# A change to a kernel

A Trainium2 kernel in raw Bass. Each change is traced through the code before it is run; then its result is given, and at the end why.

## The inputs

The reference program's inputs, by name, type and shape:

~~~text
L0_attn_x: float32 [8, 512, 128]
L0_attn_Wq: float32 [128, 128]
L0_attn_Wk: float32 [128, 128]
L0_attn_Wv: float32 [128, 128]
L0_attn_Wo: float32 [128, 128]
L0_attn_bo: float32 [128]
L0_ffn_Wr: float32 [128, 32]
L0_ffn_br: float32 [32]
L0_ffn_Wg_s: float32 [128, 64]
L0_ffn_bg_s: float32 [64]
L0_ffn_Wu_s: float32 [128, 64]
L0_ffn_bu_s: float32 [64]
L0_ffn_Wd_s: float32 [64, 128]
L0_ffn_bd_s: float32 [128]
L0_ffn_Wg: float32 [32, 128, 64]
L0_ffn_bg: float32 [32, 64]
L0_ffn_Wu: float32 [32, 128, 64]
L0_ffn_bu: float32 [32, 64]
L0_ffn_Wd: float32 [32, 64, 128]
L0_ffn_bd: float32 [32, 128]
L1_attn_w_qkv: float32 [128, 384]
L1_attn_w_out: float32 [128, 128]
L1_attn_b_out: float32 [128]
L1_attn_gamma: float32 [128]
L1_attn_beta: float32 [128]
L1_ffn_W1: float32 [8, 128, 512]
L1_ffn_b1: float32 [8, 512]
L1_ffn_W2: float32 [8, 512, 128]
L1_ffn_b2: float32 [8, 128]
L1_ffn_Wr: float32 [128, 8]
L1_ffn_br: float32 [8]
~~~

## The kernel

This version passes the check below. Parts that the changes do not touch are left out, as marked.

~~~python
from contextlib import ExitStack
import itertools
import numpy as np
import concourse.bass as bass
from concourse import mybir
ALU = mybir.AluOpType
ACT = mybir.ActivationFunctionType
AX_X = mybir.AxisListType.X
F32 = mybir.dt.float32
F32R = mybir.dt.float32r
BF16 = mybir.dt.bfloat16
U32 = mybir.dt.uint32
P = 128
D = 128
NB, S = 8, 512
NT = S // P
H, HD = 16, 8
# ... lines 18 to 49 left out
LOAD1 = NW1 * P // (NW1_LOADS * NB)
VC = HD + 1
QUAD = 4
NQ = H // QUAD
NBLK = S // 32
ONE = 1
# ... lines 56 to 76 left out
PREP = {
    "ffn0": ((0, 1, 1, 3, 4, 6, 6, 7), (8, 8, 9, 9, 10, 11, 12, 12, 13, 15, 15)),
    "ffn0 after attn0": ((4, 4, 5, 8, 8, 10, 10, 11), (12, 12, 13, 13, 13, 14, 14, 14, 15, 16, 16)),
# ... lines 80 to 89 left out
LOAD_ORDER = (6, 2, 4, 0, 1, 3, 5, 7)
# ... lines 91 to 93 left out
W1_AT = (5, 8, 11, 14)
W1_BEFORE = (4, 9, 12, 15)
HEADS_AT = (5, 7)
PC = 32
NROW = 3
PRING = 4
NS1 = NQ * NT
NF = 5
NS0 = NQ * NF
AHEAD = 8
NPAIR = 3
NP1 = 2 * NS1
PV_AT = ((-3,), (-2, -1), (), (0, 1), (2,), (3,), (4,), (5,), (6,), (7,), (), (8,), (9,), (10,), (11,), (12,))
ACT_BOTH = (0, 2, 10, 11, 13)
# ... lines 108 to 123 stand in the diff
    def begin(self, visit):
        self.base, self.k = visit * self.per, 0
    def mark(self, ins):
        ins.then_inc(self.sem, 1)
        self.k += 1
        return self.base + self.k
    def end(self):
        assert self.k == self.per, (self.k, self.per)
SLOTS = {"ffn0": NPS, "attn0": NS0, "ffn1": NJ, "attn1": NS1}
BIAS_AT = 10
class AttnMemory:
    def __init__(self, which, alloc, part):
        def sb(name, shape, dt, stack=part):
            return alloc(name, shape, dt, stack)
        self.q_st = sb(which + "_q_st", [P, NQ, S], F32R)
        if which == "attn0":
            self.k_one = sb("k_one", [P, NQ, QUAD, S], F32R)
        else:
            self.k_st = sb(which + "_k_st", [P, NQ, S], F32R)
        self.parts = sb(which + "_parts", [P, 2, 2, S], F32R)
        self.v_tok = sb(which + "_v_tok", [P, NT, NQ, QUAD, HD], F32)
        self.v_st = sb(which + "_v_st", [P, NT, NQ, QUAD, PC], F32)
        self.attn = sb(which + "_attn", [P, NBLK, PC], F32)
        with ExitStack() as shared:
            stack = shared if which == "attn0" else part
            self.o_turn = sb(which + "_o_turn", [P, NBLK, PC], F32, stack)
            self.aT = sb(which + "_aT", [P, S], F32, stack)
        self.aT_hi, self.aT_lo = sb(which + "_aT_hi", [P, S], F32R), sb(which + "_aT_lo", [P, S], F32R)
        if which == "attn0":
            self.rmax = sb("rmax", [P, 2, NT, QUAD], F32)
# ... lines 154 to 157 left out
def build(nc, x_in, w0, w1, wa, biases, bd3, rows, consts, out, scratch, mixed):
    nc.disable_value_cache = True
    ctx = ExitStack()
    with ctx:
        def sb(name, shape, dt, stack=ctx):
            return stack.enter_context(nc.sbuf_tensor(name, shape, dt))
        def sem(name):
            return ctx.enter_context(nc.semaphore(name))
        x = sb("x", [P, NB * NT, D], F32)
        wa_hi, wa_lo = sb("wa_hi", [P, 2, 4, P], F32R), sb("wa_lo", [P, 2, 4, P], F32R)
        bias = sb("bias", [P, NBIAS], F32)
        row = sb("row", [P, 4, D], F32)
# ... lines 170 to 173 left out
        mixed_sb = sb("mixed_sb", [P, S], F32)
        xnT_hi, xnT_lo = sb("xnT_hi", [P, 2, S], F32R), sb("xnT_lo", [P, 2, S], F32R)
# ... lines 176 to 181 left out
        yT = sb("yT", [P, S], F32)
        lgT = sb("lgT", [E0, S], F32)
# ... lines 184 to 198 left out
        with ExitStack() as part:
            mem0 = AttnMemory("attn0", sb, part)
        w1_hi, w1_lo = sb("w1_hi", [P, NW1, P], F32R), sb("w1_lo", [P, NW1, P], F32R)
        with ExitStack() as part:
            prod = sb("prod", [P, 2, S], F32, part)
            hid = sb("hid", [P, NHID, S], F32, part)
            h_hi, h_lo = sb("h_hi", [P, NH0, S], F32R, part), sb("h_lo", [P, NH0, S], F32R, part)
            wb = sb("wb", [P, NWB, S], F32, part)
            with ExitStack() as first_layer:
                gate = sb("gate", [P, S], F32, first_layer)
                hs = sb("hs", [P, S], F32, first_layer)
# ... lines 210 to 212 left out
        with ExitStack() as part:
            probs0 = sb("probs0", [P, NF, 2, S], F32, part)
            mx = sb("mx", [P, NT, P], F32R, part)
        with ExitStack() as part:
            probs = sb("probs", [P, PRING, QUAD, S], F32, part)
        pair = [ctx.enter_context(nc.psum_tensor(f"pair{i}", [P, 2, S], F32)) for i in range(NPAIR)]
        bank6, bank7 = (ctx.enter_context(nc.psum_tensor(f"bank{i}", [P, S], F32)) for i in (6, 7))
        bank = [pair[i // 2][:, i % 2, :] for i in range(2 * NPAIR)] + [bank6, bank7]
# ... lines 221 to 239 left out
        x_done = sem("x_done")
# ... lines 241 to 246 left out
        scr_w, st_in = sem("scratch_written"), [sem(f"stack_in{g}") for g in range(NQ)]
        init0, init1 = Steps(sem("init0_steps"), 3), Steps(sem("init1_steps"), 3)
        s_ready, k_zeroed, mx_zeroed = sem("s_ready"), sem("k_zeroed"), sem("mx_zeroed")
        s_used, neg_max = sem("s_used"), Steps(sem("neg_max_steps"), 2)
        q_ps, q_full = sem("q_ps"), sem("q_full")
        st_ready, p0_full, p0_masked, pv0_done = map(sem, ("st_ready", "p0_full", "p0_masked", "pv0_done"))
# ... lines 253 to 268 left out
        areas = scratch.rearrange("g i h r s -> (g i h r s)").bitcast(F32).rearrange(
            "(n i h r s) -> n i h r s", i=2, h=H, r=PC, s=S)
        stacks, weights = areas[0], areas[1].rearrange("i h r s -> (i h) r s")
        own = slice(I0, 2 * I0)
        w1_hif, w1_lof = (w.rearrange("p a b -> p (a b)") for w in (w1_hi, w1_lo))
        passed = {}
        class Chunk:
            def __init__(self, s, c):
                self.s, self.c, self.kind = s, c, STAGES[s]
                fixed = isinstance(c, int)
                self.first, self.last = fixed and c == 0, fixed and c == NB - 1
# ... lines 280 to 282 left out
                self.mem = {"attn0": mem0, "attn1": mem1}.get(self.kind)
# ... lines 284 to 288 left out
            def G(self):
                return self.s * NB + self.c
            @property
            def g(self):
                return self.stages_before(self.kind) * NB + self.c
            @property
            def gf(self):
                return self.stages_before("ffn") * NB + (self.c if self.kind[:3] == "ffn" else 0)
            @property
            def ga(self):
                return self.stages_before("attn") * NB + self.c
# ... lines 300 to 305 left out
            def before(self):
                if self.first:
                    return Chunk(self.s - 1, NB - 1) if self.s else None
                return Chunk(self.s, self.c - 1)
            def after(self):
                if self.last:
                    return Chunk(self.s + 1, 0) if self.s + 1 < len(STAGES) else None
                return Chunk(self.s, self.c + 1)
# ... lines 314 to 317 left out
        def products(eng, o, w_hi_, w_lo_, v_hi, v_lo, start=True, stop=True, **kw):
# ... lines 319 to 321 left out
        def reader(i, ring, n):
            if i >= ring:
                return i - ring + 1
            return max(r for r in range(n) if r % ring == i) + 1 - n
        def slot_steps(table, who, slot):
            return [step for at, engine, step in table if engine == who and at == slot]
        def prep_table(body_kind, kind, behind=""):
            norm, route = PREP[body_kind + (" after attn0" if body_kind == "ffn0" and behind == "attn0" else "")]
            steps = [(at, *step) for at, step in zip(norm, NORM_STEPS)]
            if kind[:3] == "ffn":
                return steps + [(at, *step) for at, step in zip(route, ROUTE_STEPS)]
            put = [(FIRST_PUT[body_kind], "pool", "put")] if body_kind in FIRST_PUT else []
            steps += [(at, *step) for at, step in zip(QKV_AT[body_kind], QKV_STEPS) if step[1] != "keep" or kind == "attn1"]
            return put + steps
        def run(eng, who, prep, tail_, main, between=None, begin=None):
            def body(s, c):
                ch = Chunk(s, c)
                before, after = ch.before(), ch.after()
                for slot in range(SLOTS[ch.kind]):
                    if before is not None:
                        for step in slot_steps(TAIL[ch.kind, before.kind], who, slot):
                            tail_(eng, step, before)
                    if after is not None:
                        for step in slot_steps(prep_table(ch.kind, after.kind, before.kind if before else ""), who, slot):
                            prep(eng, step, after)
# ... lines 347 to 352 left out
            if begin is not None:
                begin()
            for s in range(len(STAGES)):
                body(s, 0)
                if between is not None:
                    between(s)
                with eng.Fori(1, NB - 1) as c:
                    body(s, c)
                body(s, NB - 1)
            ch = Chunk(len(STAGES) - 1, NB - 1)
# ... lines 363 to 371 left out
        def loaded(blocks):
            return w_lo_done, max(LOAD_ORDER.index(b * P // LOAD) for b in blocks) + 1
        def load_parts(n):
            return {(GATE0 + NP) * P // LOAD: 3, (DOWN0 + NP) * P // LOAD: 5, len(loads) - 1: 1 + QUAD}.get(LOAD_ORDER[n], 1)
# ... lines 376 to 385 left out
        def weight_rows(ch):
            return (hs, slice(0, E0)) if ch.kind == "ffn0" else (lgT, slice(0, E1))
        def weights_in(ch, i):
            uses = NP // NWB * 2 * ch.stages_before("ffn0") * NB + E1 // NWB * ch.stages_before("ffn1") * NB
            mine, each = (NP // NWB, 2) if ch.kind == "ffn0" else (E1 // NWB, 1)
            return wb_in[i % NWB], 16 * (uses + each * (mine * ch.c + i // NWB + 1))
        def row_of(i):
            return row[:, i, :].unsqueeze(1).broadcast_to([P, NT, D])
        def stacks_in(ch):
            return 32 * (ch.ga + 1) + 48 * (ch.g + 1 if ch.causal else NB)
        def filled(ch, use):
            what, n = use
            if what == "k":
                return p0_full, ch.g * NS0 + n + 1
            if what == "max":
                return q_full, NQ * ch.g + max_quad(n) + 1
# ... lines 402 to 417 stand in the diff
                eng.wait_ge(ln_steps.sem, ch.G * 13 + 13)
                after_attn = ch.first and ch.s and STAGES[ch.s - 1][:4] == "attn"
                if ch.kind[:4] == "attn" and not ch.first or after_attn:
                    eng.wait_ge(v_ready, ch.stages_before("attn") * NB if after_attn else ch.ga)
                    if ch.kind == "attn0" and ch.before().first:
                        eng.wait_ge(x_done, ONE + ch.G - 1)
                    else:
                        eng.wait_ge(x_done, ONE + ch.G - 2)
                elif not ch.very_first:
                    eng.wait_ge(wT_ready, ch.gf if ch.kind[:3] == "ffn" else ch.stages_before("ffn") * NB)
                    if not ch.first and ch.before().first and ch.s and STAGES[ch.s - 1][:4] == "attn":
                        eng.wait_ge(x_done, ONE + ch.G - 1)
                for t in range(NT):
                    ins = eng.transpose(bank7[:, t * P:(t + 1) * P], xn[:, t, :], ident[:, :])
                ins.then_inc(xnT_ps, 1)
            if step == "logits":
# ... lines 434 to 436 left out
                if ch.s == FIRST1 and ch.first:
                    eng.wait_ge(w1_lo_done, ONE + 1)
                products(eng, bank7[:, :], w_hi_[:, blk, :], w_lo_[:, blk, :],
                         xnT_hi[:, ch.half, :], xnT_lo[:, ch.half, :]).then_inc(lgT_ps, 1)
            if step == "lg":
                eng.wait_ge(lgT_ready, ch.gf + 1)
                settle(eng)
                for t in range(NT):
                    ins = eng.transpose(bank7[:, t * ne:(t + 1) * ne], lgT[0:ne, t * P:(t + 1) * P], ident[0:ne, 0:ne])
                ins.then_inc(lg_ps, 1)
            if step == "wT":
                st = top0 if ch.kind == "ffn0" else top1
                eng.wait_ge(st.sem, ch.g * st.per + st.per)
                if ch.first and ch.s and STAGES[ch.s - 1] == "attn1":
                    eng.wait_ge(tail.sem, 13 * (NB - 2) + 1)
                for t in range(NT):
                    ins = eng.transpose(bank7[0:ne, t * P:(t + 1) * P], wgt[:, t, 0:ne], ident[:, :])
                ins.then_inc(wT_ps, 1)
# ... lines 455 to 458 left out
            if step in ("k", "v"):
                eng.wait_ge(lo_cut, 2 * ch.ga + "qkv".index(step))
            if step in ("q", "k"):
                i = "qk".index(step)
                products(eng, bank7[:, :], wa_hi[:, ch.layer, i, :], wa_lo[:, ch.layer, i, :],
                         xnT_hi[:, ch.half, :], xnT_lo[:, ch.half, :]).then_inc(proj_ps, 1)
            if step == "v":
                for t in range(NT):
                    ts = slice(t * P, (t + 1) * P)
                    ins = products(eng, bank7[:, ts], xnT_hi[:, ch.half, ts], xnT_lo[:, ch.half, ts],
                                   wa_hi[:, ch.layer, 2, :], wa_lo[:, ch.layer, 2, :])
                ins.then_inc(proj_ps, 1)
        def down0(eng, ch, p):
# ... lines 472 to 477 left out
            ins = products(eng, bank[5][:, :], w0_hi[:, DOWN0 + unit_of(p), :], w0_lo[:, DOWN0 + unit_of(p), :],
                           h_hi[:, p % NH0, :], h_lo[:, p % NH0, :], start=(p == 0), stop=(p == NPS - 1))
            ins.then_inc(h_used, 1)
# ... lines 481 to 488 left out
                if j == 0 and ch.s == FIRST1 and ch.first:
                    eng.wait_ge(yT_ready, ch.gf)
            ybank = bank[5 if e % 2 == 0 else 3]
            products(eng, ybank[:, :], w1_hi[:, DOWN1 + j, :], w1_lo[:, DOWN1 + j, :], h_hi[:, j % NH1, :], h_lo[:, j % NH1, :],
                     start=(j % HC == 0), stop=(j % HC == HC - 1)).then_inc(h1_used, 1)
        def pv0(eng, ch, quad, part):
            if part == 0:
                eng.wait_ge(v_put, NQ * ch.ga + quad + 1)
            if part == 0 and quad % 2 == 0 and not ch.first:
                eng.wait_ge(o_turned, 2 * ch.ga + quad // 2)
            elif part == 0 and quad == 2:
                eng.wait_ge(o_turned, 2 * ch.ga + 1)
            eng.wait_ge(p0_masked, ch.g * NS0 + quad * NF + (2, 4, 5)[part])
# ... lines 502 to 508 stand in the diff
                                     stop=(quad % 2 == 1 and kb == 2), skip_group_check=True)
            ins.then_inc(pv0_done, 1)
        def taken_wait(ch, m):
            who, back = taken_by(m % NP1), 0 if m >= 0 else 1
            return p1_ready[who], ROUND + (ch.g - back) * taken(NP1, who) + taken(m % NP1 + 1, who)
        def pv1(eng, ch, n):
            quad, kb, i = n // NT, n % NT, ch.g * NS1 + n
            if kb == 0:
                eng.wait_ge(v_put, NQ * ch.ga + quad + 1)
            if n == 0 and ch.first:
                eng.wait_ge(x_done, ONE + ch.s * NB)
            if kb == 0 and quad % 2 == 0:
                eng.wait_ge(o_turned, 2 * ch.ga + quad // 2)
            for h in range(2):
                eng.wait_ge(*taken_wait(ch, 2 * n + h))
            for j in range(QUAD):
                ins = eng.matmul(bank6[PC * j:PC * (j + 1), :], mem1.v_st[:, kb, quad, j, :],
                                 probs[:, n % PRING, j, :], start=(n % 8 == 0), stop=(n % 8 == 7))
            ins.then_inc(pv1_done, 1)
        def pe_tail(eng, step, ch):
            mem = ch.mem
            if step in DOWNS:
                if ch.kind == "ffn0":
                    down0(eng, ch, NPS - LAG + DOWNS.index(step))
                else:
                    down1(eng, ch, NJ - LAG + DOWNS.index(step))
            if step == "y_tok":
# ... lines 536 to 539 left out
                eng.wait_ge(x_done, ONE + ch.G)
                if ch.s == FIRST1 - 1 and ch.last or ch.s == FIRST1 and ch.first:
                    eng.wait_ge(b2_folded, 1)
                for t in range(NT):
                    ins = eng.transpose(bank6[:, t * P:(t + 1) * P], yT[:, t * P:(t + 1) * P], ident[:, :])
                ins.then_inc(y_tok, 1)
# ... lines 546 to 548 left out
            if step == "pv_2":
                pv0(eng, ch, NQ - 1, 2)
            if step == "proj":
                eng.wait_ge(aT_lo_ready, ch.ga + 1)
                if ch.kind == "attn1" and isinstance(ch.c, int) and ch.c == NB - 2:
                    eng.wait_ge(aff_ready, ch.gf + 1)
                elif ch.last or ch.causal and isinstance(ch.c, int) and ch.c == NB - 2:
                    eng.wait_ge(wT_ready, ch.gf + 1)
                    eng.wait_ge(x_done, ONE + ch.G)
                else:
                    eng.wait_ge(v_ready, ch.ga + 3)
                for t in range(NT):
                    ts = slice(t * P, (t + 1) * P)
                    ins = products(eng, bank7[:, ts], mem.aT_hi[:, ts], mem.aT_lo[:, ts],
                                   wa_hi[:, ch.layer, WO, :], wa_lo[:, ch.layer, WO, :])
                ins.then_inc(o_ps, 1)
# ... lines 565 to 576 left out
        def pe_ffn1(eng, ch, j):
            if j == 0 and ch.s == FIRST1 and ch.first:
                eng.wait_ge(w1_lo_done, ONE + NW1_LOADS * NB)
                eng.wait_ge(x_done, ONE + ch.G - 1)
                for e in range(E1):
                    shifted = range(e * HC + 1, (e + 1) * HC, 2)
                    for i, (k, w) in enumerate(itertools.product(shifted, (w1_hi, w1_lo))):
                        ins = eng.matmul(bank6[:, e:e + 1], w[:, DOWN1 + k, :].bitcast(F32), bias[:, B1 + k:B1 + k + 1],
                                         start=(i == 0), stop=(i == HC - 1))
                ins.then_inc(b2_ps, 1)
                eng.wait_ge(silu_ready, ROUND + ch.gf * NPS)
                eng.wait_ge(prod_ready, ROUND + ch.gf * NPS)
                eng.wait_ge(hid_ready, ROUND + ch.gf * NPS)
            behind = reader(j, NU, NJ) - 1
            eng.wait_ge(lo1v_ready if behind % 2 else hid1_ready, ROUND + ch.g * (NJ // 2) + behind // 2 + 1)
            products(eng, unit_bank(j)[:, :], w1_hi[:, UP1 + j, :], w1_lo[:, UP1 + j, :],
# ... lines 593 to 611 stand in the diff
                else:
                    o = pair[b][:, half, (384, 384, 256, 256)[fill]:S]
                    if fill > 1:
                        o = o.rearrange("p (t s) -> p t s", s=P)
# ... lines 616 to 632 stand in the diff
            for t in range(NT):
                ins = eng.matmul(pair[b][:, 0, t * P:(t + 1) * P], mx[:, t, :], ident_r[:, :], start=False, stop=True, skip_group_check=True)
            ins.then_inc(q_ps, 1)
        def pe_attn0(eng, ch, n):
            quad, fill = n // NF, n % NF
            if n == 0 and ch.first:
                eng.wait_ge(silu_ready, ROUND + ch.gf * NPS)
                eng.wait_ge(prod_ready, ROUND + ch.gf * NPS)
                eng.wait_ge(hid_ready, ROUND + ch.gf * NPS)
                eng.wait_ge(yT_ready, ch.gf)
                for i, (what, m) in enumerate(AHEAD_USES):
                    behind = [u for u in AHEAD_USES[:i] if ring(u) == ring((what, m))]
# ... lines 645 to 671 stand in the diff
                eng.wait_ge(st_in[quad], stacks_in(ch))
            if n == 0 and ch.first:
                eng.wait_ge(ze_ready, ROUND + ch.stages_before("ffn1") * NB * E1)
            for h in range(2):
                m = 2 * n + h
                if m >= NPAIR or not ch.first:
                    eng.wait_ge(*taken_wait(ch, m - NPAIR if m >= NPAIR else max(k for k in range(NP1) if k % NPAIR == m) - NP1))
                for j in range(2):
                    rows_ = slice(PC * (2 * h + j), PC * (2 * h + j) + NROW * HD)
                    ins = eng.matmul(pair[m % NPAIR][:, j, :], mem1.k_st[rows_, quad, kb * P:(kb + 1) * P], mem1.q_st[rows_, quad, :],
                                     start=True, stop=True)
                ins.then_inc(s1_ps, 1)
            for m in PV_AT[n]:
                if m >= 0:
                    pv1(eng, ch, m)
                elif not ch.first:
                    pv1(eng, ch.before(), m + NS1)
        def act_prep(eng, step, ch):
            ne, br = (E0, BR0) if ch.kind == "ffn0" else (E1, BR1)
            if step == "hi":
                eng.wait_ge(xnT_ps, ONE + ch.G + 1)
# ... lines 693 to 706 left out
            if step == "wT_out":
                eng.wait_ge(wT_ps, ch.gf + 1)
                dst, rows_ = weight_rows(ch)
                if ch.very_first:
                    eng.wait_ge(hs_zeroed, 1)
                elif ch.kind == "ffn0":
                    eng.wait_ge(lo_ready, ROUND + (ch.g - 1) * NPS + 1)
                    eng.wait_ge(w_out, 16 * ch.gf)
                eng.activation(dst[rows_, :], bank7[0:ne, :], ACT.Copy).then_inc(wT_ready, 1)
            if step in ("q_hi", "k_hi"):
                i = "qk".index(step[0])
                eng.wait_ge(proj_ps, 3 * ch.ga + i + 1)
                eng.activation(ch.mem.parts[:, i, 0, :], bank7[:, :], ACT.Copy, scale=SCALE if i == 0 else 1.0).then_inc(hi_cut, 1)
            if step == "v_out":
                eng.wait_ge(proj_ps, 3 * ch.ga + 3)
                eng.wait_ge(v_put, NQ * ch.ga)
# ... lines 723 to 735 left out
        def act_ffn0(eng, ch, p):
# ... lines 737 to 750 left out
            if ch.s == FIRST1 - 1 and p in W1_AT:
                i = W1_AT.index(p)
# ... lines 753 to 761 left out
                i, half = j // 2, NJ // 2
                eng.wait_ge(u1_ready, ch.g * NJ + j + 1)
                eng.wait_ge(lo1p_ready, ROUND + ch.g * half + reader(i, NHID, half))
                eng.activation(hid[:, i % NHID, :], unit_bank(j)[:, :], ACT.Relu, bias=bias[:, B1 + j:B1 + j + 1]).then_inc(hid1_ready, 1)
                if j == 0 and ch.s == FIRST1 and ch.first:
                    eng.wait_ge(h_used, ROUND + ch.gf * NPS)
                eng.wait_ge(hid1_ready, ROUND + ch.g * half + i + 1)
                eng.wait_ge(h1_used, ROUND + ch.g * NJ + reader(j, NH1, NJ))
                eng.activation(h_hi[:, j % NH1, :], hid[:, i % NHID, :], ACT.Copy).then_inc(hi1a_ready, 1)
        def rows_to_stack(eng, ch, quad, b):
            eng.wait_ge(q_ps, NQ * ch.g + quad + 1)
            eng.activation(mem0.q_st[:, quad, :], pair[b][:, 0, :], ACT.Copy).then_inc(q_full, 1)
        def act_attn0(eng, ch, n):
            quad, fill = n // NF, n % NF
# ... lines 776 to 787 stand in the diff
                eng.wait_ge(x_done, ONE + ch.s * NB)
            eng.wait_ge(pv1_done, ROUND + i - PRING + 1)
            for m in (2 * n, 2 * n + 1):
                if taken_by(m) == "act":
                    eng.wait_ge(s1_ps, ch.g * NP1 + m + 1)
                    eng.activation(probs[:, n % PRING, 2 * (m % 2):2 * (m % 2) + 2, :], pair[m % NPAIR][:, :, :], ACT.Relu).then_inc(
                        p1_ready["act"], 1)
        def dve_prep(eng, step, ch):
            if step == "ln_a":
                st = ln_steps
                st.begin(ch.G)
                if ch.s:
                    eng.wait_ge(x_done, ONE + ch.G - NB + 1)
                elif ch.very_first:
                    eng.wait_ge(x_in_sem, 16)
                elif ch.before().first:
# ... lines 804 to 814 left out
            if step in ("xn_a", "xn_b"):
                st = ln_steps
                eng.wait_ge(rstd_ready, ch.G + 1)
                eng.wait_ge(xnT_ps, ONE + ch.G)
                before = ch.before()
                if before is not None and before.kind == "attn1":
                    eng.wait_ge(kept, before.g + 1)
# ... lines 822 to 968 left out
        def take_half(eng, ch, half):
            mem, n = ch.mem, 2 * ch.ga + half
            if ch.causal:
                eng.wait_ge(pv0_done, 3 * (NQ * ch.g + 2 * half + 2))
# ... lines 973 to 977 left out
            if ch.causal and half:
                eng.wait_ge(x_done, ONE + ch.G)
# ... lines 980 to 1004 left out
        def maximum(eng, ch, f, b):
            quad, fill, m = f // NF, f % NF, mem0
            k = ch.g * NS0 + f + 1
            q = m.rmax[:, quad % 2, :, :]
            src = pair[b]
            eng.wait_ge(s_ready, k)
            heads = slice(0, QUAD) if fill == NF - 1 else slice(2 * Q_FILLS[fill][0], 2 * Q_FILLS[fill][0] + 2)
            if fill == NF - 1:
                eng.tensor_reduce(q[:, 1, :].rearrange("p (h b) -> p b h", b=2), src[:, :, :].rearrange("p b (h s) -> p b h s", h=2),
                                  AX_X, ALU.max).then_inc(s_used, 1)
            elif len(Q_FILLS[fill][1]) == 1:
                eng.tensor_reduce(q[:, 3, heads], src[:, :, :], AX_X, ALU.max).then_inc(s_used, 1)
            else:
                eng.tensor_reduce(q[:, 2, heads], src[:, :, 0:384], AX_X, ALU.max)
                eng.tensor_reduce(q[:, 0, heads], src[:, :, 384:S], AX_X, ALU.max).then_inc(s_used, 1)
            if fill == NF - 1:
                st = neg_max
                st.begin(NQ * ch.g + quad)
                eng.wait_ge(s_used, k)
                eng.wait_ge(mx_zeroed, 1)
                if quad or not ch.first:
                    eng.wait_ge(q_ps, NQ * ch.g + quad)
                mx_hi, mx_lo = (mx[:, :, :].rearrange("p t (h r) -> p t h r", r=PC)[:, :, :, NROW * HD + i] for i in range(2))
# ... lines 1028 to 1031 left out
        def dve_attn0(eng, ch, n):
            if n == 0 and ch.first:
                for f in range(AHEAD):
                    maximum(eng, ch, f, ring(("q", f - AHEAD)))
                    if f == 0:
                        eng.memset(mx[:, :, :].bitcast(F32), 0.0).then_inc(mx_zeroed, 1)
            f = n + AHEAD
            if f < NS0:
                maximum(eng, ch, f, ring(("q", n)))
            elif not ch.last:
                maximum(eng, ch.after(), f - NS0, ring(("q", n)))
            if n == HALF_AT["attn0"]:
                take_half(eng, ch, 0)
        def dve_attn1(eng, ch, n):
# ... lines 1046 to 1049 left out
            for m in (2 * n, 2 * n + 1):
                if taken_by(m) == "dve":
                    eng.wait_ge(s1_ps, ch.g * NP1 + m + 1)
                    eng.tensor_scalar(probs[:, n % PRING, 2 * (m % 2):2 * (m % 2) + 2, :], pair[m % NPAIR][:, :, :], 0.0, None,
                                      ALU.max).then_inc(p1_ready["dve"], 1)
        def dve_tail(eng, step, ch):
            if step == "combine":
                combine(eng, ch, E1 - 1)
            if step == "x_up":
                eng.wait_ge(y_tok, ch.gf + 1)
                settle(eng)
                eng.scalar_tensor_tensor(xs_of(ch), bank6[:, :].rearrange("p (t d) -> p t d", d=D), 0.5, xs_of(ch),
                                         ALU.mult, ALU.add).then_inc(x_done, 1)
# ... lines 1063 to 1071 left out
            if step == "res" and ch.causal:
                eng.wait_ge(o_ps, ch.ga + 1)
                eng.wait_ge(x_biased, ch.ga + 1)
                eng.tensor_tensor(xs_of(ch), ob, xs_of(ch), ALU.add).then_inc(x_done, 1)
# ... lines 1076 to 1098 left out
        def pool_prep(eng, step, ch):
# ... lines 1100 to 1102 left out
            if step == "keep":
                eng.wait_ge(ln_steps.sem, ch.G * 13 + 13)
                if not ch.first:
                    eng.wait_ge(x_done, ONE + ch.G - 1)
                eng.tensor_tensor(attn1_xk[:, ch.parity, :, :], xn[:, :, :], row_of(1), ALU.add).then_inc(kept, 1)
            if step == "put":
                for quad in range(NQ):
                    put_values(eng, ch, quad)
        def pool_tail(eng, step, ch):
# ... lines 1112 to 1114 left out
            if step == "y_add":
# ... lines 1116 to 1120 left out
                eng.tensor_tensor(xs_of(ch), xs_of(ch), xk, ALU.add).then_inc(x_done, 1)
        def put_values(eng, ch, quad):
            if ch is None or ch.kind[:4] != "attn":
# ... lines 1124 to 1129 left out
            if not ch.first and ch.causal:
                eng.wait_ge(pv0_done, 3 * (NQ * (ch.g - 1) + quad + 1))
            elif not ch.first:
                eng.wait_ge(pv1_done, ROUND + (ch.g - 1) * NS1 + (quad + 1) * NT)
            settle(eng)
            at = VC * (quad % 2)
            eng.tensor_copy(ch.mem.v_st[:, :, quad, :, at:at + HD], ch.mem.v_tok[:, :, quad, :, :]).then_inc(v_put, 1)
        def pool_attn(eng, ch, slot):
# ... lines 1138 to 1141 left out
            if slot in put_at[:-1]:
                put_values(eng, ch.after(), put_at.index(slot))
            if slot == put_at[-1] and not ch.first:
                put_values(eng, ch, NQ - 1)
            if ch.causal:
                mask(eng, ch, slot)
        def mask(eng, ch, n):
            fill = n % NF
            eng.wait_ge(p0_full, ch.g * NS0 + n + 1)
            settle(eng)
            if fill < NF - 1:
                tile = probs0[:, fill, :, 0:P if fill < 2 else 2 * P]
            else:
                tile = probs0[:, fill, :, :].rearrange("p b (k s) -> p (b k) s", s=2 * P)[:, :, 0:P]
            eng.affine_select(tile, tile, pattern=[[0, 2 if fill < 2 else 4], [1, P]], compare_op=ALU.is_ge, fill=0.0,
                              base=0, channel_multiplier=-1).then_inc(p0_masked, 1)
        def pool_main(eng, ch, slot):
            if ch.kind == "ffn0":
                p = slot
                if ch.s == 0 and ch.first and p < H:
# ... lines 1162 to 1165 left out
                    eng.memset(mem0.k_one[:, i // QUAD, i % QUAD, :].bitcast(F32), 0.0).then_inc(k_zeroed, 1)
                if ch.s == FIRST1 - 1 and p in W1_AT:
                    i = W1_AT.index(p)
# ... lines 1169 to 1174 left out
            elif ch.kind == "ffn1":
# ... lines 1176 to 1182 left out
        def write_stacks(eng, ch):
            if not ch.first or not ch.causal:
                eng.wait_ge(st_in[NQ - 1], stacks_in(ch) - (80 if ch.causal else 32))
            for i in range(2):
                for part in range(2):
                    eng.wait_ge(lo_cut if part else hi_cut, 2 * ch.ga + i + 1)
                    rows_ = [r for r in range(NROW) if (r == (1 if i == 0 else 2)) == (part == 1)]
                    for r in rows_:
                        eng.dma_start(stacks[i, :, r * HD:(r + 1) * HD, :],
                                      ch.mem.parts[:, i, part, :].bitcast(F32)).then_inc(scr_w, 16)
        def read_stacks(eng, ch, g):
            if g == 0:
                eng.wait_ge(scr_w, 32 + (ch.ga + 1) * 2 * NROW * 16)
            if not ch.first and ch.causal:
                eng.wait_ge(st_ready, (ch.g - 1) * NS0 + (g + 1) * NF)
            elif not ch.first:
# ... lines 1199 to 1201 left out
            q_src, k_src = (stacks[i, g * QUAD:(g + 1) * QUAD, :, :] for i in range(2))
            eng.dma_start(ch.mem.q_st[:, g, :].bitcast(F32), q_src.rearrange("h r s -> (h r) s")).then_inc(st_in[g], 16)
            if ch.causal:
                for j in range(QUAD):
                    eng.dma_start(mem0.k_one[PC * j:PC * (j + 1), g, j, :].bitcast(F32), k_src[j]).then_inc(st_in[g], 16)
            else:
                eng.dma_start(mem1.k_st[:, g, :].bitcast(F32), k_src.rearrange("h r s -> (h r) s")).then_inc(st_in[g], 16)
        def heads_out(eng, ch):
            eng.wait_ge(aT_ready, ch.ga + 1)
            settle(eng)
            heads = mixed[bass.ds(ch.ga, 1), :, :].rearrange("g (a j d) s -> g j a d s", j=QUAD, d=HD)[0]
            for j in range(QUAD):
                eng.dma_start(heads[j], ch.mem.aT[PC * j:PC * (j + 1), :]).then_inc(perm_out, 16)
# ... lines 1215 to 1221 left out
        def store_weights(eng, ch):
            ne = E0 if ch.kind == "ffn0" else E1
            src, rows_ = weight_rows(ch)
            eng.wait_ge(wT_ready, ch.gf + 1)
            settle(eng)
            eng.dma_start(weights[bass.ds(ch.gf, 1), 0:ne, :].rearrange("g e s -> (g e) s"), src[rows_, :]).then_inc(w_out, 16)
        def spread(eng, ch, i):
            if i == 0:
                eng.wait_ge(w_out, 16 * (ch.gf + 1))
            before = ch.before()
# ... lines 1232 to 1236 left out
            elif before is not None and before.kind == "ffn0":
                eng.wait_ge(prod_ready, ROUND + before.g * NPS + NP - NWB + i + 2)
            elif before is not None and before.kind == "attn1":
                eng.wait_ge(pv1_done, ROUND + NB * NS1)
            elif before is not None and before.kind == "ffn1":
                eng.wait_ge(ze_ready, ROUND + before.g * E1 + E1 - NWB + i + 1)
# ... lines 1243 to 1245 left out
            for k, e in enumerate(experts):
                src = weights[bass.ds(ch.gf, 1), e:e + 1, :].rearrange("g e s -> (g e) s").broadcast_to([n, S])
                eng.dma_start(wb[n * k:n * (k + 1), i % NWB, :], src).then_inc(weights_in(ch, i)[0], 16)
        def w1_piece(eng, ch, i):
            eng.wait_ge(w1_lo_done, ONE + NW1_LOADS * ch.c + i)
            eng.dma_start(stage_w1[:, :], w1[:, bass.ds((NW1_LOADS * ch.c + i) * LOAD1, LOAD1)]).then_inc(w1_in, 16)
        def dma_body(eng, s, c):
            ch = Chunk(s, c)
            before, after = ch.before(), ch.after()
            if ch.kind == "ffn0":
                for p in range(NWB, NP):
                    if s == FIRST1 - 1 and p in W1_BEFORE:
                        w1_piece(eng, ch, W1_BEFORE.index(p))
                    spread(eng, ch, p)
                    if ch.first and before is not None and before.kind == "attn0":
                        if p == HEADS_AT[0]:
                            heads_out(eng, before)
                        if p == HEADS_AT[1]:
                            heads_back(eng, before)
# ... lines 1265 to 1267 left out
            if ch.kind == "attn0":
                if not ch.last:
                    write_stacks(eng, after)
                    read_stacks(eng, after, 0)
                if before.kind == "attn0":
                    heads_out(eng, before)
                if not ch.last:
                    read_stacks(eng, after, 1)
                if before.kind == "attn0":
                    heads_back(eng, before)
                if not ch.last:
                    for g in range(2, NQ):
                        read_stacks(eng, after, g)
            if ch.kind != "attn0" and after is not None and after.kind[:4] == "attn":
                write_stacks(eng, after)
                for g in range(NQ):
                    read_stacks(eng, after, g)
            if after is not None and after.kind[:3] == "ffn":
                store_weights(eng, after)
                for i in range(NWB):
                    spread(eng, after, i)
        block = ctx.enter_context(nc.Block())
        @block.sync
        def _(eng):
            def load(n):
# ... lines 1293 to 1295 left out
                at, packed = stage_w[:, n % 4, :], LOAD_ORDER[n]
                if packed == (GATE0 + NP) * P // LOAD:
                    assert (GATE0 + NP) * P % LOAD == 0
                    eng.dma_start(at[:, 0:I0], src[:, 0:I0]).then_inc(w_in[n % 4], 16)
                    eng.dma_start(at[:, I0:P], w0[:, (UP0 + NP) * P:(UP0 + NP) * P + I0]).then_inc(w_in[n % 4], 16)
                    eng.dma_start(at[:, P:cols], src[:, P:cols]).then_inc(w_in[n % 4], 16)
                elif packed == (DOWN0 + NP) * P // LOAD:
                    a = (DOWN0 + NP) * P % LOAD
                    eng.dma_start(at[:, 0:a], src[:, 0:a]).then_inc(w_in[n % 4], 16)
                    eng.dma_start(at[:, a + P:cols], src[:, a + P:cols]).then_inc(w_in[n % 4], 16)
                    eng.dma_start(at[0:E0, a:a + P], bd3[0:E0, :]).then_inc(w_in[n % 4], 16)
                    eng.dma_start(at[E0:I0, a:a + P], src[I0 + E0:P, a:a + P]).then_inc(w_in[n % 4], 16)
                    eng.dma_start(at[own, a:a + P], src[0:I0, a:a + P]).then_inc(w_in[n % 4], 16)
                elif n < len(loads) - 1:
                    eng.dma_start(stage_w[:, n % 4, 0:cols], src).then_inc(w_in[n % 4], 16)
                else:
                    eng.dma_start(stage_w[:, n % 4, 0:cols - P], src[:, 0:cols - P]).then_inc(w_in[n % 4], 16)
                    by_strip = src[:, cols - P:cols].rearrange("(g j d) n -> j g d n", j=QUAD, d=HD)
                    for j in range(QUAD):
                        eng.dma_start(stage_w[PC * j:PC * (j + 1), n % 4, cols - P:cols], by_strip[j]).then_inc(w_in[n % 4], 16)
# ... lines 1316 to 1323 left out
            eng.dma_start(x[:, NT:NB * NT, :], x_in[:, NT:NB * NT, :]).then_inc(x_in_sem, 16)
# ... lines 1325 to 1333 left out
            for i, src in enumerate((mixed_sb, mem0.aT)):
                eng.dma_start(stacks[i, :, NROW * HD:PC, :], src[:, :]).then_inc(scr_w, 16)
            for s in range(len(STAGES)):
                dma_body(eng, s, 0)
                with eng.Fori(1, NB - 1) as c:
                    dma_body(eng, s, c)
                dma_body(eng, s, NB - 1)
            s = len(STAGES) - 1
            with eng.Fori(0, NB) as c:
                eng.wait_ge(x_done, ONE + s * NB + c + 1)
                eng.dma_start(out[:, bass.ds(c * NT, NT), :], x[:, bass.ds(c * NT, NT), :]).then_inc(out_sem, 16)
            eng.wait_ge(out_sem, 16 * NB)
        @block.gpsimd
        def _(eng):
# ... lines 1348 to 1351 left out
            eng.memset(mem0.aT[:, :], 1.0).then_inc(zeroed, 1)
# ... lines 1353 to 1358 left out
        def _(eng):
# ... lines 1360 to 1364 left out
            def main(eng, ch, slot):
# ... lines 1366 to 1369 left out
                elif ch.kind == "ffn1":
                    act_ffn1(eng, ch, slot)
                elif ch.kind == "attn1":
# ... lines 1373 to 1377 left out
        def _(eng):
            for counts in (x_done, w1_lo_done):
                eng.sem_inc(counts, ONE)
# ... lines 1381 to 1389 left out
            def ones(s):
                if s + 1 < len(STAGES) and STAGES[s + 1] == "attn1":
                    eng.wait_ge(x_done, ONE + s * NB)
# ... lines 1393 to 1398 left out
                if s + 1 < len(STAGES) and STAGES[s + 1] == "attn0":
                    st = init0
                    st.begin(0)
                    v = st.mark(eng.memset(mem0.v_st[:, :, :, :, :], 0.0))
                    eng.wait_ge(st.sem, v)
                    values_ones(st, mem0)
                    st.end()
            def values_ones(st, mem):
                for half in range(2):
                    at = VC * half + HD
                    st.mark(eng.memset(mem.v_st[:, :, half:NQ:2, :, at:at + 1], 1.0))
            def main(eng, ch, slot):
# ... lines 1411 to 1414 left out
                elif ch.kind == "ffn1":
                    dve_ffn1(eng, ch, slot)
                elif ch.kind == "attn1":
# ... lines 1418 to 1422 left out
        def _(eng):
            for counts in (xnT_ps,):
                eng.sem_inc(counts, ONE)
# ... lines 1426 to 1428 left out
            def main(eng, ch, slot):
                if ch.kind == "ffn0":
                    pe_ffn0(eng, ch, slot)
                elif ch.kind == "ffn1":
                    pe_ffn1(eng, ch, slot)
                elif ch.kind == "attn1":
# ... lines 1435 to 1438 left out
def _layout(i):
# ... lines 1440 to 1461 left out
    for j in range(QUAD):
        for c in range(2 * VC):
            consts[32 * j + c, C_OSEL + j * VC + c % VC] = 1
    for part in range(NPART):
        for e in range(E0):
            at = C_SEL0 + e * I0
            consts[part * E0 + e, at:at + I0] = 1
        for e in range(E1):
            consts[part * E1 + e, C_SEL1 + e * P:C_SEL1 + (e + 1) * P] = 1
    x = f["L0_attn_x"].reshape(NB * NT, P, D).transpose(1, 0, 2)
# ... lines 1472 to 1488 left out
~~~

## The check

Each version is built for the chip and then run in the instruction-level simulator with its race detector on. The run must end, and the outputs must be finite and agree with the reference within bounds. A version can fail by a data race, a semaphore race, a deadlock, NaN or inf, wrong values, a read of memory that it has not written, or a refusal by the build. The simulator fills memory that was never written with NaN and refuses most reads of bytes that still belong to an earlier tile.

## Change 1, to the kernel above

~~~diff
--- before.py
+++ after.py
@@ -108,16 +108,16 @@
 HALF_AT = {"attn0": 13, "attn1": 10}
 PUT_AT = {"attn0": (11, 13, 18, 3), "attn1": (9, 10, 15, 2)}
 Q_FILLS = ((0, ((3, 0),)), (1, ((3, 0),)), (0, ((2, 0), (0, 384))), (1, ((2, 0), (0, 384))), (None, ((1, 0),)))
-K_FILLS = ((0, ((0, 0),)), (1, ((0, 0),)), (0, ((1, P), (3, 0))), (1, ((1, P), (3, 0))), (None, ((2, 0),)))
+K_FILLS = ((0, ((0, 0),)), (1, ((0, 0),)), (1, ((1, P), (3, 0))), (0, ((1, P), (3, 0))), (None, ((2, 0),)))
 LOAD = 1024
-MAX_AT = (4, 9, 14, 19)
-USES = tuple(u for n in range(NS0) for u in (("q", n),) + ((("max", n),) if n in MAX_AT else ()) + (("k", n),))
-AHEAD_USES = tuple((what, n - NS0) for what, n in USES if n >= NS0 - AHEAD and what != "k" and (what, n) != ("max", MAX_AT[-2]))
+MAX_AT = (3, 8, 13, 18)
+QUERY_USES = tuple(u for n in range(NS0) for u in (("q", n),) + ((("max", n),) if n in MAX_AT else ()))
+AHEAD_USES = tuple((what, n - NS0) for what, n in QUERY_USES if n >= NS0 - AHEAD and (what, n) != ("max", MAX_AT[-2]))
 def max_quad(n):
-    return (n + 1) // NF
+    return (n + 2) // NF
 def ring(use):
     what, n = use
-    return (USES.index((what, n % NS0)) - (len(USES) if n < 0 else 0)) % NPAIR
+    return 2 if what == "k" else QUERY_USES.index((what, n % NS0)) % 2
 class Steps:
     def __init__(self, sem, per):
         self.sem, self.per = sem, per
@@ -402,16 +402,21 @@
             return s_used, ch.g * NS0 + n + AHEAD + 1
         def in_chunk(ch, use):
             return use[0] == "k" or not ch.last or use[1] < (NS0 - AHEAD if use[0] == "q" else MAX_AT[-1])
-        def last_reader(ch, use):
-            k = USES.index(use)
-            for b in range(k - 1, -1, -1):
-                if b % NPAIR == k % NPAIR and in_chunk(ch, USES[b]):
-                    return filled(ch, USES[b])
+        def wait_pair(eng, ch, use):
+            what, n = use
+            if what == "k":
+                if n:
+                    eng.wait_ge(*filled(ch, ("k", n - 1)))
+                elif not ch.first:
+                    eng.wait_ge(*filled(ch.before(), ("k", NS0 - 1)))
+                return
+            for other in reversed(QUERY_USES[:QUERY_USES.index(use)]):
+                if ring(other) == ring(use) and in_chunk(ch, other):
+                    return eng.wait_ge(*filled(ch, other))
             if ch.first:
-                what, n = max((u for u in AHEAD_USES if ring(u) == k % NPAIR), key=AHEAD_USES.index)
-                return (s_used, n + AHEAD + 1) if what == "q" else (q_full, 1)
-            b = max(b for b in range(len(USES)) if b % NPAIR == k % NPAIR)
-            return filled(ch.before(), USES[b])
+                what, n = [u for u in AHEAD_USES if ring(u) == ring(use)][-1]
+                return eng.wait_ge(*((s_used, n + AHEAD + 1) if what == "q" else (q_full, 1)))
+            eng.wait_ge(*filled(ch.before(), [u for u in QUERY_USES if ring(u) == ring(use)][-1]))
         def pe_prep(eng, step, ch):
             w_hi_, w_lo_, blk, ne = (w0_hi, w0_lo, WR0, E0) if ch.kind == "ffn0" else (w1_hi, w1_lo, WR1, E1)
             if step == "turn":
@@ -502,7 +507,7 @@
             for kb in ((0,), (1, 3), (2,))[part]:
                 q0 = kb * P
                 for j in range(QUAD):
-                    fill = (j // 2, 2 + j // 2, 4)[part]
+                    fill = [heads_in(K_FILLS, f) for f in range(NF)].index(heads_in(K_FILLS, 0 if j < 2 else 1), 2 * part) if part < 2 else 4
                     at = (0, P if kb == 1 else 0, 256 * (j // 2))[part]
                     ins = eng.matmul(bank6[PC * j:PC * (j + 1), q0:S], mem0.v_st[:, kb, quad, j, :],
                                      probs0[:, fill, j % 2, at:at + S - q0], start=(quad % 2 == 0 and kb == 0),
@@ -593,19 +598,25 @@
                      xnT_hi[:, ch.half, :], xnT_lo[:, ch.half, :]).then_inc(u1_ready, 1)
             if j >= LAG:
                 down1(eng, ch, j - LAG)
-        def heads_in(fill):
-            which = Q_FILLS[fill][0]
-            return range(QUAD) if which is None else (2 * which, 2 * which + 1)
-        def scores_by_query(eng, ch, f, b):
-            quad, fill = f // NF, f % NF
-            if fill == 0:
-                eng.wait_ge(st_in[quad], stacks_in(ch))
-            for j in heads_in(fill):
-                at0 = 256 * (j // 2) if fill == NF - 1 else 0
-                for i, (qt, at) in enumerate(Q_FILLS[fill][1]):
-                    w, at = (qt + 1) * P, at + at0
-                    eng.matmul(pair[b][:, j % 2, at:at + w], mem0.q_st[:, quad, qt * P:(qt + 1) * P],
-                               mem0.k_one[:, quad, j, 0:w], start=(i == 0 and at0 == 0), stop=True, skip_group_check=True)
+        def heads_in(fills, fill):
+            which = fills[fill][0]
+            return range(QUAD) if which is None else range(2 * which, 2 * which + 2)
+        def strip(j):
+            return slice(PC * j, PC * (j + 1))
+        def query_scores(eng, quad, fill, j, b):
+            at0 = 256 * (j // 2) if fill == NF - 1 else 0
+            for i, (qt, at) in enumerate(Q_FILLS[fill][1]):
+                w, at = (qt + 1) * P, at + at0
+                eng.matmul(pair[b][:, j % 2, at:at + w], mem0.q_st[strip(j), quad, qt * P:(qt + 1) * P],
+                           mem0.k_one[strip(j), quad, j, 0:w], start=(i == 0 and at0 == 0), stop=True, skip_group_check=True)
+        def key_scores(eng, quad, fill, j, b):
+            at0 = 256 * (j // 2) if fill == NF - 1 else 0
+            for i, (kb, at) in enumerate(K_FILLS[fill][1]):
+                w, at = S - kb * P, at + at0
+                ins = eng.matmul(pair[b][:, j % 2, at:at + w], mem0.k_one[strip(j), quad, j, kb * P:(kb + 1) * P],
+                                 mem0.q_st[strip(j), quad, kb * P:S], start=(i == 0 and at0 == 0), stop=True, skip_group_check=True)
+            return ins
+        def mask_queries(eng, fill, b):
             for half in range(2):
                 if fill == NF - 1:
                     o = pair[b][:, half, :].rearrange("p (h s) -> p h s", h=2)[:, :, P:2 * P]
@@ -616,17 +627,13 @@
                 ins = eng.matmul(o, identb, neg if fill < 2 else neg.unsqueeze(1).broadcast_to([P, 2, P]),
                                  start=False, stop=True, skip_group_check=True)
             ins.then_inc(s_ready, 1)
-        def scores_by_key(eng, ch, f, b):
+        def query_fill(eng, ch, f, b):
             quad, fill = f // NF, f % NF
             if fill == 0:
-                eng.wait_ge(q_full, NQ * ch.g + quad + 1)
-            for j in heads_in(fill):
-                at0 = 256 * (j // 2) if fill == NF - 1 else 0
-                for i, (kb, at) in enumerate(K_FILLS[fill][1]):
-                    w, at = S - kb * P, at + at0
-                    ins = eng.matmul(pair[b][:, j % 2, at:at + w], mem0.k_one[:, quad, j, kb * P:(kb + 1) * P],
-                                     mem0.q_st[:, quad, kb * P:S], start=(i == 0 and at0 == 0), stop=True, skip_group_check=True)
-            ins.then_inc(st_ready, 1)
+                eng.wait_ge(st_in[quad], stacks_in(ch))
+            for j in heads_in(Q_FILLS, fill):
+                query_scores(eng, quad, fill, j, b)
+            mask_queries(eng, fill, b)
         def maxima_to_rows(eng, ch, quad, b):
             eng.wait_ge(neg_max.sem, 2 * (NQ * ch.g + quad + 1))
             eng.matmul(pair[b][:, 0, :], ident_r[:, :], mem0.q_st[:, quad, :], start=True, stop=False, skip_group_check=True)
@@ -645,27 +652,42 @@
                     if behind:
                         eng.wait_ge(s_used if behind[-1][0] == "q" else q_full, behind[-1][1] + AHEAD + 1 if behind[-1][0] == "q" else 1)
                     if what == "q":
-                        scores_by_query(eng, ch, m + AHEAD, ring((what, m)))
+                        query_fill(eng, ch, m + AHEAD, ring((what, m)))
                     else:
                         maxima_to_rows(eng, ch, 0, ring((what, m)))
             f, owner = n + AHEAD, ch
             if f >= NS0:
                 f, owner = f - NS0, None if ch.last else ch.after()
+            if n == NF - 1 and ch.first:
+                eng.wait_ge(x_done, ONE + ch.s * NB)
+            if fill == 0:
+                eng.wait_ge(q_full, NQ * ch.g + quad + 1)
+            wait_pair(eng, ch, ("k", n))
+            keys = list(heads_in(K_FILLS, fill))
             if owner is not None:
-                eng.wait_ge(*last_reader(ch, ("q", n)))
-                scores_by_query(eng, owner, f, ring(("q", n)))
-            if n in MAX_AT and in_chunk(ch, ("max", n)):
-                eng.wait_ge(*last_reader(ch, ("max", n)))
-                maxima_to_rows(eng, ch if max_quad(n) < NQ else ch.after(), max_quad(n) % NQ, ring(("max", n)))
+                if f % NF == 0:
+                    eng.wait_ge(st_in[f // NF], stacks_in(owner))
+                wait_pair(eng, ch, ("q", n))
+                queries = list(heads_in(Q_FILLS, f % NF))
+                beside = [j for j in keys if j not in queries[:2]][:2]
+                for j in queries[:2]:
+                    query_scores(eng, f // NF, f % NF, j, ring(("q", n)))
+                keys = beside + [j for j in keys if j not in beside]
+            for j in keys:
+                ins = key_scores(eng, quad, fill, j, ring(("k", n)))
+            ins.then_inc(st_ready, 1)
+            if owner is not None:
+                for j in queries[2:]:
+                    query_scores(eng, f // NF, f % NF, j, ring(("q", n)))
+                mask_queries(eng, f % NF, ring(("q", n)))
             if quad and fill == 1:
                 pv0(eng, ch, quad - 1, 2)
-            if n == NF - 1 and ch.first:
-                eng.wait_ge(x_done, ONE + ch.s * NB)
-            eng.wait_ge(*last_reader(ch, ("k", n)))
-            scores_by_key(eng, ch, n, ring(("k", n)))
             if fill == NF - 1:
                 pv0(eng, ch, quad, 0)
                 pv0(eng, ch, quad, 1)
+            if n in MAX_AT and in_chunk(ch, ("max", n)):
+                wait_pair(eng, ch, ("max", n))
+                maxima_to_rows(eng, ch if max_quad(n) < NQ else ch.after(), max_quad(n) % NQ, ring(("max", n)))
         def pe_attn1(eng, ch, n):
             quad, kb, i = n // NT, n % NT, ch.g * NS1 + n
             if kb == 0:
@@ -776,12 +798,12 @@
             if n == 0 and ch.first:
                 rows_to_stack(eng, ch, 0, ring(("max", MAX_AT[-1] - NS0)))
                 eng.wait_ge(x_done, ONE + ch.s * NB)
-            if n in MAX_AT and in_chunk(ch, ("max", n)):
-                rows_to_stack(eng, ch if max_quad(n) < NQ else ch.after(), max_quad(n) % NQ, ring(("max", n)))
             if quad or not ch.first:
                 eng.wait_ge(pv0_done, 3 * (NQ * ch.g + quad - 1) + 1 + fill // 2)
             eng.wait_ge(st_ready, ch.g * NS0 + n + 1)
             eng.activation(probs0[:, fill, :, :], pair[ring(("k", n))][:, :, :], ACT.Exp).then_inc(p0_full, 1)
+            if n in MAX_AT and in_chunk(ch, ("max", n)):
+                rows_to_stack(eng, ch if max_quad(n) < NQ else ch.after(), max_quad(n) % NQ, ring(("max", n)))
         def act_attn1(eng, ch, n):
             i = ch.g * NS1 + n
             if n == 0 and ch.first:
~~~

### Trace

1. Hunks in order.
 - K_FILLS swaps the head pairs of fills 2 and 3. MAX_AT becomes (3, 8, 13, 18). QUERY_USES replaces USES. `ring` gives key fills pair 2, while query and max uses alternate on pairs 0 and 1.
 - `last_reader` becomes `wait_pair` (semaphores p0_full, s_used, q_full).
 - `pv0` finds its probs0 fill by searching K_FILLS.
 - The score matmuls now contract 32 partitions, `strip(j)`, instead of 128. They are split into `query_scores`, `key_scores` and `mask_queries`.
 - `pe_attn0` interleaves query and key heads, reorders `keys`, and moves the max to the slot's end.
 - `act_attn0` moves `rows_to_stack` after the Exp.

2. Are the new operands legal and equal in value? `mem0.k_one[strip(j), quad, j, ...]` and `mem0.q_st[strip(j), quad, ...]` both start at partition 32j with 32 rows, which is a legal row group. `read_stacks` writes `k_one[PC * j:PC * (j + 1), g, j, :]` and all 128 rows of `q_st[:, g, :]`. `k_one` was zeroed outside strip j, so dropping the other 96 rows leaves the sum unchanged. The names `strip` and `heads_in(fills, fill)` are defined in `build` before any call. This closes.

3. Does `pv0` pick the right fill? The head ranges of K_FILLS are [0-1], [2-3], [2-3], [0-1], [0-3]. For part 0, j<2 gives index 0 and j≥2 gives 1. For part 1, searching from 2, j<2 gives 3 and j≥2 gives 2. That matches the swap. Part 1 waits for p0_masked at quad*NF+4, which covers both fills, and fill 4 is fixed for part 2.

4. Ring of the query uses. The order is q0 q1 q2 q3 max3 q4 ... q8 max8 ... max18 q19, 24 entries, so parity carries over chunks. For q4 (index 5) `wait_pair` finds q3 (index 3): s_used for f=11. For max3 (index 4) it finds q2. For q5 (index 6) it finds max3: q_full NQ*g+2, raised by ACT in slot 3. In the prefill, q12 to q19 without max13 have pairs 0,1,1,0,1,0,1,1 with max18 on 0. The repeated pair is handled by `behind[-1]`. The DVE `maximum` uses the same `ring` values.

5. Can slots wait in a circle? At n=3, `max_quad(3)` = 1, needing neg_max of quad 1, hence s_ready up to f=9, issued at n=1. At n=5 the keys need q_full for quad 1, which ACT raises after the Exp of n=3; that Exp needs st_ready 4, raised earlier in slot 3. In the last chunk queries stop at n=12, max13 belongs to quad 3 and is kept, and max18 is dropped by `in_chunk`. The counts rise in order, and no cycle appears.

6. Is pair 2 free for keys? ("k", n) waits for p0_full of n-1, so the Exp has read the pair. At n=0 of a first chunk the waits on silu_ready, prod_ready, hid_ready and yT_ready are still in front. The x_done wait at n=4 now precedes both score streams of that slot, and still the first `pv0` of the chunk. This closes too.

7. Does the new order of heads respect the accumulate flags? `key_scores` has `start=(i == 0 and at0 == 0)` with `at0 = 256 * (j // 2) if fill == NF - 1 else 0`. In fill 4, heads 0 and 1 start their banks, while heads 2 and 3 have start=False at columns 256 to 511. In the Trainium skill's PSUM page, a matmul with the first flag clears the written bits of the whole 2 KiB bank in the quadrants it writes, and one without the flag adds wherever the bit is set. So heads 0 and 1 must come before heads 2 and 3 in fill 4.

8. Run n=4 of the first chunk.
 - fill=4 and keys=[0,1,2,3]. f=12 and f%NF=2, where Q_FILLS[2] has which=0, so queries=[0,1].
 - `beside = [j for j in keys if j not in queries[:2]][:2]` gives [2,3].
 - `keys = beside + [j for j in keys if j not in beside]` gives [2,3,0,1].
 - The query matmuls go to pair 0 or 1 and do not touch pair 2's bits.

9. State of pair 2 at that point. n=3 is K_FILLS[3] = (0, ((1, P), (3, 0))). In each bank, j%2, it writes 128 to 511 with start, then 0 to 127 without. All 512 columns over 128 partitions therefore have the bit set, and the Exp's read does not clear bits.

10. The matmuls of n=4. Key head 2 writes pair 2 bank 0 at 256 to 511 with start=False. The bits are set, so it adds to head 0's kb=1 scores for queries 256 to 511. Key head 3 does the same in bank 1. Then head 0 has start=True at 0 to 255: it clears the bank's bits, not the data, and overwrites its own columns only. The Exp of slot 4 reads the whole pair, so heads 2 and 3 of key block 2 get exp(new + old) rather than exp(new).

11. Does anything repair or hide it? `wait_pair` only orders accesses. `mask` zeroes the non-causal elements of probs0 only. `pv0` part 2 uses fill 4 at `256 * (j // 2)`, exactly the damaged half for j=2 and 3. The ones column of v_st normalises by a sum including these wrong weights, but blocks 0, 1 and 3 are unaffected, so the ratio is wrong.

12. How often? For n=4, 9, 14 and 19, f%5=2 always, so the bad order occurs in every chunk with a next query owner. Only n=14 and n=19 of a last chunk have owner None and keep [0,1,2,3]. Correctness therefore breaks for most heads 2 and 3 of the quads.

13. Are the values finite? Key scores carry minus the row maximum from `maxima_to_rows`. Both addends are about at most 0 on causal entries, because the stale kb=1 columns at queries 256 and up are causal. The exponent shrinks, and non-causal entries are replaced afterwards. NaN is not expected.

14. Query fills: is the same trap there? Fill 4 of queries comes at f%5=4, where queries[:2] are heads 0 and 1, with heads 2 and 3 later, and `mask_queries` last. Starts come first, so the query side is sound. It is only the key reordering that breaks.

15. Row tiles. In the prefill, `query_fill` for fill 4 issues heads 0, 1, 2, 3 back to back. Heads 0 and 2 use different row groups and one bank. The Trainium skill's PSUM page says that different row tiles must not write one bank at the same time. In the owner-present slots a matmul on the same strip is interposed. Matmuls are stated to complete in program order, and whether the simulator reports this overlap is not shown, so it remains a possible earlier race.

16. Weighing. The stale accumulation in fill 4 follows from the printed flags on every schedule, with no wait able to change it. The row-tile bank conflict is possible but depends on the detector. The forecast is finite but wrong attention outputs.

Verdict before the run: it gives wrong values (chance of passing: 4 in 100).

### Result

The version failed with a data race.

~~~text
PsumBankConflict: PSUM bank conflict (core 0): PE WRITE(pair1) and the earlier PE WRITE(pair1) both use PSUM bank 2, partitions 0-31, and nothing orders them: the earlier instruction is PE instruction #1391 and engine PE is only synchronized with PE instructions through #1384. PSUM collision: two Tensor Engine matmuls from different row tiles (stationary operands at SBUF partitions 0 and 64, tiling mode 32x128) write the same PSUM bank quadrant (partitions 0-127 and 0-127) without ordering. The PE array runs different row tiles of one tiling mode concurrently; on trn2 this is NRT error 1004 (PSUM_COLLISION) at 4 or more fp32 columns per matmul and silently wrong sums at 1-2 columns.
Prior Instruction I-15913 :  PE Matmult wait:S[s_used]>=3 out=[dt.float32@pair1_set:[[1024, 128], [1, 256]]] in=[dt.float32r@k_one_set:[[8192, 32], [1, 256]], dt.float32r@attn0_q_st_set+128:[[2048, 32], [1, 128]]] start_tensor_calc=True stop_tensor_calc=True tile_size=(32, 128) tile_position=(0, 0) 
Current Instruction I-15915 :  PE Matmult out=[dt.float32@pair1_set+256:[[1024, 128], [1, 256]]] in=[dt.float32r@k_one_set+525312:[[8192, 32], [1, 256]], dt.float32r@attn0_q_st_set+131200:[[2048, 32], [1, 128]]] start_tensor_calc=False stop_tensor_calc=True tile_size=(32, 128) tile_position=(64, 0) 
~~~

## Trying a fix

Step 15 found it: I-15913 is head 0 of query fill 4 at partition 0, I-15915 head 2 at 64, both in pair1's bank 2. Key fill 4 shares the slip and has steps 8-10's start order. Fill 4 needs one row tile and starting heads first.

~~~diff
--- before.py
+++ after.py
@@ -602,18 +602,18 @@
             which = fills[fill][0]
             return range(QUAD) if which is None else range(2 * which, 2 * which + 2)
-        def strip(j):
-            return slice(PC * j, PC * (j + 1))
+        def strip(fill, j):
+            return slice(0, P) if fill == NF - 1 else slice(PC * j, PC * (j + 1))
         def query_scores(eng, quad, fill, j, b):
             at0 = 256 * (j // 2) if fill == NF - 1 else 0
             for i, (qt, at) in enumerate(Q_FILLS[fill][1]):
                 w, at = (qt + 1) * P, at + at0
-                eng.matmul(pair[b][:, j % 2, at:at + w], mem0.q_st[strip(j), quad, qt * P:(qt + 1) * P],
-                           mem0.k_one[strip(j), quad, j, 0:w], start=(i == 0 and at0 == 0), stop=True, skip_group_check=True)
+                eng.matmul(pair[b][:, j % 2, at:at + w], mem0.q_st[strip(fill, j), quad, qt * P:(qt + 1) * P],
+                           mem0.k_one[strip(fill, j), quad, j, 0:w], start=(i == 0 and at0 == 0), stop=True, skip_group_check=True)
         def key_scores(eng, quad, fill, j, b):
             at0 = 256 * (j // 2) if fill == NF - 1 else 0
             for i, (kb, at) in enumerate(K_FILLS[fill][1]):
                 w, at = S - kb * P, at + at0
-                ins = eng.matmul(pair[b][:, j % 2, at:at + w], mem0.k_one[strip(j), quad, j, kb * P:(kb + 1) * P],
-                                 mem0.q_st[strip(j), quad, kb * P:S], start=(i == 0 and at0 == 0), stop=True, skip_group_check=True)
+                ins = eng.matmul(pair[b][:, j % 2, at:at + w], mem0.k_one[strip(fill, j), quad, j, kb * P:(kb + 1) * P],
+                                 mem0.q_st[strip(fill, j), quad, kb * P:S], start=(i == 0 and at0 == 0), stop=True, skip_group_check=True)
             return ins
         def mask_queries(eng, fill, b):
@@ -673,5 +673,6 @@
                 for j in queries[:2]:
                     query_scores(eng, f // NF, f % NF, j, ring(("q", n)))
-                keys = beside + [j for j in keys if j not in beside]
+                if fill < NF - 1:
+                    keys = beside + [j for j in keys if j not in beside]
             for j in keys:
                 ins = key_scores(eng, quad, fill, j, ring(("k", n)))
~~~

Fill 4 contracts all 128 rows, where k_one is zero outside its head's strip, so both heads of a bank share one row tile. Its keys run as heads 0, 1, 2, 3, so each bank's start comes first. Fills 0 to 3 keep their strips, one head per bank. The mask matmuls already followed strip matmuls without complaint. A hidden deadlock remains possible, since key 1 now waits for the first Exp and the tail slots are left out. Chance of passing: 73 in 100.

The patched version passed the check.

The run confirms that fill 4 on full rows with its keys in ascending order passes; the patched version was not run on a chip. It cures both faults rather than quieting the check. The new head order was not tested without the wider rows. The feared deadlock did not appear. Given up are the 32-row strips of all four heads in fill 4, and the `beside` order of its keys. Fills 0 to 3 keep both.

## Why change 1 failed

The deciding rule is in the Trainium skill's PSUM page: different row tiles of one tiling mode may not write one bank and quadrant together, and disjoint columns do not help. Before the change these score matmuls contracted all 128 rows, so they had no differing row tiles. A chip would be harmed: the page measured error 1004 at 4 or more fp32 columns per matmul, and these have 256. This kernel on a chip: not run.

The trace in hindsight. Step 15 reached the place and the rule, then left it as "a possible earlier race". It set "Matmuls are stated to complete in program order" against the rule. But completion order does not stop row tiles from running at once, and the same PSUM page lists this pair as a measured collision. With no wait between the two heads, the conflict was certain in the prefill, before the key fill of n = 4.

Step 15's comfort that "a matmul on the same strip is interposed" fails for the key fill: at n = 4 the keys run 2, 3, 0, 1, so heads 2 and 0 share a bank with only head 3 between. At n = 1 key head 2 does lie between query heads 0 and 2, on head 2's strip, but there is no wait there either, and nothing shown says that it orders head 0's tile. Step 2 checked only legality and value, and step 14's "sound" covered flags alone. Step 16 then ranked the row-tile conflict as only "possible" and forecast wrong values, where the run stopped at the race.

The second fault, steps 7 to 12, follows from the flags; its wrong values were not run. The patched version lacks it: under `if fill < NF - 1:` the keys of fill 4 keep their ascending order, so heads 0 and 1 start their banks first.

To carry over. When full-array matmuls are narrowed to 32-row strips, list for each PSUM bank the stationary start partitions of successive writers. Two different row tiles of one tiling mode that write one bank and quadrant need a wait or an explicit drain between them, even at disjoint columns.
